# A change to a kernel

A Trainium2 kernel in raw Bass. Each change is traced through the code before it is run; then its result is given, and at the end why.

## The kernel

This version passes the check below. Parts that the changes do not touch are left out, as marked.

~~~python
# ... lines 1 to 7 stand in the diff
    ALU, ACT, AX = mybir.AluOpType, mybir.ActivationFunctionType, mybir.AxisListType
    N, F = x.shape
    E = src.shape[0]
    L = conv_wT.shape[0]
    G = 3 * F
    HID = l1_w1T.shape[1]
    P = 128
    GP = 125
    PM = GP // 16 * 16
    T = N // GP
    assert T * GP == N and (N + P - 1) // P == T
    FT = N // P
    LR = N - FT * P
    rows = lambda t: min(P, N - t * P)
    NG = (N + 2 * P - 1) // (2 * P)
    FG = N // (2 * P)
    TL = 2 * NG
    rows2 = lambda u: min(P, (N - 2 * P * (u // 2) - u % 2 + 1) // 2)
# ... lines 26 to 51 stand in the diff
    MAGIC = 12582912.0
    TC = 4
    CH = [(t, min(TC, T - t)) for t in range(0, T, TC)]
    NC = len(CH)
    width = lambda c: min(TC * P, N - TC * P * c)
    CU = [(TC * c, min(TC, TL - TC * c)) for c in range(NC)]
    parts = lambda c: [(CU[c][0], CU[c][1], P)] if rows2(CU[c][0]) == P else [
        (u, 1, rows2(u)) for u in range(CU[c][0], CU[c][0] + CU[c][1])]
# ... lines 60 to 67 stand in the diff
        def sb(name, shape, dt):
            return ctx.enter_context(nc.sbuf_tensor(name, shape, dt))
        def sem(name):
            return ctx.enter_context(nc.semaphore(name))
# ... lines 72 to 82 left out
        AT = sb("AT", [128, T * DP + 256 * NG - DP], FP8)
        CT = sb("CT", [128, NG * SC * 2], FP8)
        HT = sb("HT", [128, N], F32)
        H16 = sb("H16", [128, 2, TL, 2, F], F16)
        AT3 = AT[:, 0:T * DP].rearrange("p (t d) -> p t d", t=T)
# ... lines 88 to 90 left out
        tail16 = sb("tail16", [128, 128], F16)
        ident = sb("ident", [128, 128], F32)
        ident16 = sb("ident16", [128, 128], F16)
        comb = sb("comb", [128, 2, G], F32)
        whh = sb("whh", [128, G], F32)
        aggS = sb("aggS", [128, TC * P], F32)
        rS = sb("rS", [128, TC * P], F32)
        zS = sb("zS", [128, TC * P], F32)
        nS = sb("nS", [128, TC * P], F32)
        bias = sb("bias", [128, 16], F32)
        dec1 = sb("dec1", [128, F], F32)
        dec2 = sb("dec2", [128, F], F32)
        dec2b = sb("dec2b", [128, F], F32)
        yS = sb("yS", [128, TC * F], F32)
        deg = sb("deg", [128, T], F32)
# ... lines 106 to 109 left out
        mv = sb("mv", [128, TL, 2], F32)
        lnsc = sb("lnsc", [128, TL], F32)
        chk = sb("chk", [128, 4], F32)
        flag_f = sb("flag_f", [1, 4], F32)
        flag = sb("flag", [1, 1], I32)
        mhalf = sb("mhalf", [128, TL], F32)
        lnb = sb("lnb", [128, TL], F32)
# ... lines 117 to 123 stand in the diff
            n = size
            for s in shape[1:]:
                n *= s
            v = carve(CT, o[0], shape, dt)
            o[0] += (n + 31) // 32 * 32
            return v
        samp_i = early([GP, NS, RL], I32)
        samp = early([GP, NS], F32)
        row_len = early([GP, 1], F32)
        wtop = early([GP, KW * PW], F32)
        full = early([GP, KW * PW], F32)
        part = early([GP, KW * PW], F32)
        wtop_p = early([PW, KW], F32)
        inrow = early([PW, KW, NS], F32)
# ... lines 138 to 153 stand in the diff
        wih = early([128, G], F32)
        combS = early([128, L, G], F32)
        assert o[0] <= NG * SC * 2, o[0]
# ... lines 157 to 165 left out
        w1 = late([128, HID], F32)
# ... lines 167 to 191 left out
        gb2 = spare(1, [128, 1], F32)
# ... lines 193 to 226 stand in the diff
        sum_ready = sem("sum_ready"); sum_copied = sem("sum_copied"); hidden_product = sem("hidden_product")
        reset_product = sem("reset_product"); update_product = sem("update_product")
        input_product = sem("input_product"); reset_gate = sem("reset_gate"); update_gate = sem("update_gate")
        new_gate = sem("new_gate"); reset_hidden = sem("reset_hidden"); new_input = sem("new_input")
        state_ready = sem("state_ready"); state_hi = sem("state_hi")
        state_lo = sem("state_lo")
        degree_summed = sem("degree_summed"); small_set = sem("small_set")
        tail_doubled = sem("tail_doubled"); tail_cleared = sem("tail_cleared"); columns_moved = sem("columns_moved")
# ... lines 235 to 268 left out
        def general_vector(dve):
            n = [0]
            def link(ins):
                n[0] += 1
                ins.then_inc(general_chain, 1)
                dve.wait_ge(general_chain, n[0])
# ... lines 275 to 282 left out
            def edges(first, to, frm, fi, ti):
                with dve.Fori(0, T) as k:
                    dve.wait_ge(gedges_loaded, (first + k + 1) * 32)
                    dve.sem_inc(general_tick, 1)
                    with dve.Fori(0, EC) as i:
# ... lines 288 to 290 left out
                        else:
                            b = dve.value_load(ebuf[0:1, fi, bass.ds(i, 1)], min_val=0, max_val=N - 1)
                            ins = nc.vector.tensor_tensor(to[:, bass.ds(a, 1)], to[:, bass.ds(a, 1)],
# ... lines 294 to 422 left out
        def general_scalar(act):
            def normalized(k):
                act.wait_ge(gnorm_ready, k + 1)
                if k:
                    act.wait_ge(gnormal_transposed, NC)
                for t in range(T):
                    nc.scalar.activation(gU[:, t, :], gX[:, t, :], ACT.Relu, bias=lnb[0:GP, t:t + 1],
                                         scale=lnsc[0:GP, t:t + 1]).then_inc(gtile_normalized, 1)
                for c, (t0, nt) in enumerate(CH):
                    act.wait_ge(gnormal_transposed, k * NC + c + 1)
                    nc.scalar.activation(gB[:, t0 * GP:(t0 + nt) * GP], PS[TB][:, 0:nt * GP], ACT.Copy).then_inc(gnormal_copied, 1)
# ... lines 434 to 452 left out
            for c, (t0, nt) in enumerate(CH):
                act.wait_ge(gdec1_product, c + 1)
                nc.scalar.activation(gB[:, t0 * GP:(t0 + nt) * GP], PS[RB][:, 0:nt * GP], ACT.Relu,
                                     bias=bias[:, B_D1:B_D1 + 1]).then_inc(gdec1_relu, 1)
                act.wait_ge(gdec2_biased, c + 1)
                nc.scalar.activation(yS[0:GP, 0:nt * F], yS[0:GP, 0:nt * F], ACT.Sigmoid).then_inc(gsigmoid_ready, 1)
                act.wait_ge(ginput2_ready, c + 1)
            normalized(1)
            for c, (t0, nt) in enumerate(CH):
                act.wait_ge(gexpand_product, c + 1)
                for k in range(HID // F):
                    nc.scalar.activation((gH1, gH2)[k][:, t0 * GP:(t0 + nt) * GP], PS[RB + k][:, 0:nt * GP], ACT.Relu,
                                         bias=bias[:, B_L1 + k:B_L1 + k + 1]).then_inc(gexpand_relu, 1)
        @block.sync
        def _(sp):
# ... lines 468 to 495 stand in the diff
                                       in_=AT[0:n, t * DP:t * DP + 256 * NG].bitcast(BF16)).then_inc(columns_moved, 16)
            order = [FT] + list(range(FT))
# ... lines 498 to 549 left out
            with sp.If(sp.value_load(flag[0:1, 0:1], min_val=0, max_val=1000) > 0):
# ... lines 551 to 572 left out
                                 gX[:, t0:t0 + nt, :]).then_inc(goutput_stored, 16)
# ... lines 574 to 628 stand in the diff
                pool.wait_ge(input2_hi, c + 1)
# ... lines 630 to 633 left out
            for c, (t0, nt) in enumerate(CU):
                pool.wait_ge(variances_ready, len(NORMS) + 2 + c)
                pool.tensor_tensor(lnsc[0:P, t0:t0 + nt], mv[0:P, t0:t0 + nt, 1], mhalf[0:P, 0:nt], ALU.pow
                                   ).then_inc(roots_ready, 1)
# ... lines 638 to 654 left out
        def _(dve):
            n = [0]
            def link(ins):
                n[0] += 1
                ins.then_inc(vector_chain, 1)
                dve.wait_ge(vector_chain, n[0])
            dve.wait_ge(samples_loaded, 32)
# ... lines 662 to 664 left out
            nc.vector.scalar_tensor_tensor(part, wtop, samp[:, 0:1], full, ALU.is_lt, ALU.subtract).then_inc(compares_ready, 1)
            dve.wait_ge(window_starts, 3)
            dve.wait_ge(samples_counted, 1)
# ... lines 668 to 675 stand in the diff
                link(last)
# ... lines 677 to 722 stand in the diff
                    j = u0 - CU[c][0]
                    y = yS[0:k, j * F:(j + nu) * F].rearrange("p (t f) -> p t f", t=nu)
                    last = nc.vector.tensor_tensor(y, PS[CB][0:k, j * F:(j + nu) * F].rearrange("p (t f) -> p t f", t=nu),
                                                   dec2b[0:k, :].unsqueeze(1).to_broadcast([k, nu, F]), ALU.add)
                last.then_inc(dec2_biased, 1)
            def decoded(c):
                if c == 0:
                    dve.wait_ge(x_reloaded, 48)
# ... lines 731 to 872 left out
            with dve.If(dve.value_load(flag[0:1, 0:1], min_val=0, max_val=1000) > 0):
# ... lines 874 to 880 stand in the diff
                ks = slice(k * PW, (k + 1) * PW)
# ... lines 882 to 940 stand in the diff
                                                   HT[:, (t0 + j) * P:(t0 + j) * P + k], ident[:, :])
                    last.then_inc(encoded_transposed, 1)
            def aggregate(bank, w, n0, l, ready=None, between=None):
# ... lines 944 to 969 left out
            def gates(l, q, c):
# ... lines 971 to 981 stand in the diff
                    pe.wait_ge(comb_loaded[l % 2], 16 * (l // 2 + 1))
                nc.tensor.matmul(PS[RB][:, 0:w], cl[:, 0:F], aggS[:, 0:w], start=False, stop=True).then_inc(reset_product, 1)
                nc.tensor.matmul(PS[ZB][:, 0:w], cl[:, F:2 * F], aggS[:, 0:w], start=False, stop=True).then_inc(update_product, 1)
                pe.wait_ge(new_input, q) if q else None
                nc.tensor.matmul(PS[IB][:, 0:w], cl[:, 2 * F:G], aggS[:, 0:w], start=True, stop=True).then_inc(input_product, 1)
            def decode1(c):
                n0, w = CH[c][0] * P, width(c)
# ... lines 989 to 991 left out
                nc.tensor.matmul(PS[TB][:, 0:w], dec1[:, :], HT[:, n0:n0 + w], start=True, stop=True).then_inc(dec1_product, 1)
# ... lines 993 to 1003 left out
            def permute_scales():
                pe.wait_ge(roots_ready, len(NORMS) + 1)
# ... lines 1006 to 1016 left out
            def aggregate_part(q, g):
# ... lines 1018 to 1033 stand in the diff
                    aggregate_part(*PART[b])
            pe.wait_ge(ident16_set, 1)
            for l in range(L):
                for c in range(NC):
                    q = l * NC + c
                    if AHEAD <= q:
                        n0, w = CH[c][0] * P, width(c)
# ... lines 1041 to 1046 left out
                        aggregate(agg_bank(q), w, n0, l, ready=ready, between=between).then_inc(sum_ready, 1)
# ... lines 1048 to 1155 left out
        def _(act):
            def decode_sig(c):
                act.wait_ge(dec2_biased, c + 1)
                for u0, nu, k in parts(c):
                    y = yS[0:k, (u0 - CU[c][0]) * F:(u0 - CU[c][0] + nu) * F]
                    last = nc.scalar.activation(y, y, ACT.Sigmoid)
                last.then_inc(sigmoid_ready, 1)
# ... lines 1163 to 1170 stand in the diff
                k = rows(t)
                nc.scalar.activation(junk[0:k, :], AT3[0:k, t, 0:N], ACT.Copy, saturate=False,
                                     accum_out=deg[0:k, t:t + 1]).then_inc(degree_summed, 1)
# ... lines 1174 to 1180 left out
            def second_input(c):
# ... lines 1182 to 1185 left out
                for t in range(t0, t0 + nt):
                    k = rows2(t)
# ... lines 1188 to 1246 stand in the diff
                for c in range(NC + 2):
# ... lines 1248 to 1301 left out
            for c in range(1, NC + 2):
                if c <= NC:
                    w = width(c - 1)
                    for k in range(HID // F):
# ... lines 1306 to 1308 left out
                        nc.scalar.activation((rS, zS)[k][:, 0:w], PS[RB + k][:, 0:w], ACT.Relu,
                                             bias=bias[:, B_L1 + k:B_L1 + k + 1]).then_inc(expand_relu, 1)
                if c >= 1 and c <= NC:
# ... lines 1312 to 1314 left out
                    for j in range(nt):
                        k = rows2(t0 + j)
                        last = nc.scalar.activation(Z16[0:k, t0 + j, 0, :], PS[IB][0:k, j * F:j * F + F], ACT.Copy,
                                                    scale=dinvs[0:k, t0 + j:t0 + j + 1])
                    last.then_inc(projected_hi, 1)
            for c in range(NC):
# ... lines 1321 to 1324 left out
                nc.scalar.activation(aggS[:, 0:w], PS[AGG[c % 2]][:, 0:w], ACT.Copy, scale=1.0 / S0
                                     ).then_inc(sum2_copied, 1)
# ... lines 1327 to 1333 stand in the diff
    a = {k: np.asarray(v) for k, v in inputs.items()}
    g = lambda n: a['L0_gnn_' + n]
    f = lambda n: a['L1_gnn_' + n]
# ... lines 1337 to 1343 stand in the diff
        'gru_wihT': c(g('gru_wih').T), 'gru_whhT': c(g('gru_whh').T),
        'gru_bih': c(g('gru_bih').reshape(3, H).T), 'gru_bhh': c(g('gru_bhh').reshape(3, H).T),
        'dec_w1T': c(g('dec_w1').T), 'dec_b1': c(g('dec_b1').reshape(-1, 1)),
# ... lines 1347 to 1350 left out
def kernel(**inputs):
# ... lines 1352 to 1357 left out
    args = [nc.dram_tensor(f"in_{n}", arrays[n].shape, mybir.dt.from_np(arrays[n].dtype),
                           kind="ExternalInput").ap() for n in _IN]
# ... lines 1360 to 1363 left out
~~~

## The check

Each version is built for the chip and then run in the instruction-level simulator with its race detector on. The run must end, and the outputs must be finite and agree with the reference within bounds. A version can fail by a data race, a semaphore race, a deadlock, NaN or inf, wrong values, a read of memory that it has not written, or a refusal by the build. The simulator fills memory that was never written with NaN and refuses most reads of bytes that still belong to an earlier tile. The race detector takes semaphore waits and drains, with what follows from them, as order. Queue order serves between TensorE's matmuls and transposes, except in the row-tile case below; on another engine it does not order a compute instruction's write after an earlier compute instruction's read, whatever the distance. It also counts as data races, when nothing orders them, two engines on one PSUM bank and 32-partition quadrant, reads included; two matmuls from different row tiles of one tiling mode into one bank and quadrant; and two Pool instructions in which different Q7 cores both read or both write the same 16 partitions, the cores being counted from each operand's start partition. A wait on an engine's compute instruction covers its earlier compute instructions. Most reads of SBUF or PSUM bytes last written under another tensor's name are refused, padding included.

## Change 1, to the kernel above

~~~diff
--- before.py
+++ after.py
@@ -1,7 +1,7 @@
 import concourse.bass as bass
 from concourse import mybir
 from contextlib import ExitStack
-def gnn_kernel(nc, x, src, dst, enc_w1T, enc_b1, enc_w2T, enc_b2, conv_wT, gru_wihT, gru_whhT,
+def gnn_kernel(nc, x, src, dst, edges, enc_w1T, enc_b1, enc_w2T, enc_b2, conv_wT, gru_wihT, gru_whhT,
                gru_bih, gru_bhh, dec_w1T, dec_b1, dec_w2T, dec_b2, l1_w1T, l1_b1, l1_w2T, l1_b2, out):
     F32, F16, BF16, I32 = mybir.dt.float32, mybir.dt.float16, mybir.dt.bfloat16, mybir.dt.int32
     FP8 = mybir.dt.float8e3
@@ -26,26 +26,25 @@
     nodes = lambda u, n0=0: slice(2 * P * (u // 2) + u % 2 - n0, 2 * P * (u // 2) + u % 2 - n0 + 2 * rows2(u) - 1, 2)
     SC = FT * P + 64
     assert LR <= 64 and FG * 2 == FT
-    W = 4
-    KW = 7
-    PW = 112
-    assert KW * PW * W >= N
-    DP = (N + W - 1) // W * W
-    NW = DP // W
-    RL = 17
+    W = 5
+    KW = 5
+    PW = 128
+    NW = N // W
+    DP = N + 3
+    assert NW * W == N and KW * PW >= NW
+    RL = 5
     NR = E // RL
     assert NR * RL == E
     SL = 128
-    TR = (E - SL) // RL + 2
-    TM = (TR - 1) // 16 * 16
     NS = NR // GP
     assert NS * GP == NR
-    J = 14
-    GW = [5, 5, 4]
-    NBT = KW * PW // J
+    J = 16
+    GW = J // 2
+    NBT = (NW + J - 1) // J
     BL = 4
-    BANKS = 3
-    assert sum(GW) == J and PW % J == 0 and NBT % BL == 0 and BL * len(GW) % BANKS == 0
+    assert PW % J == 0
+    groups = lambda b: [min(GW, NW - b * J - GW * g) for g in range(2) if NW - b * J - GW * g > 0]
+    NGR = sum(len(groups(b)) for b in range(NBT))
     TOP = 4096.0
     assert TOP > KW * PW * W
     LIMIT = 1000.0
@@ -60,8 +59,6 @@
     NORMS = [(0, 4), (4, NC)]
     S0 = 64.0
     S1 = 1024.0
-    src_t, dst_t = src.tensor, dst.tensor
-    table = nc.dram_tensor("edge_table", (TR, 2 * SL), I32, kind="Internal").ap()
     comb_dram = nc.dram_tensor("comb_scratch", (L, F, G), F32, kind="Internal").ap()
     ctx = ExitStack()
     with ctx:
@@ -117,7 +114,8 @@
         X32 = H16[:, 1, :, :, :].rearrange("p t h f -> p (t h f)").bitcast(F32).rearrange("p (t f) -> p t f", t=TL)
         S16 = yS[:, :].bitcast(F16).rearrange("p (h n) -> p h n", h=2)
         (B_R, B_Z, B_HN, B_IN, B_E1, B_E2, B_D1, B_L1) = range(8)
-        PS = [ctx.enter_context(nc.psum_tensor(f"PS{i}", [128, 512], F32)) for i in range(8)]
+        PSA = ctx.enter_context(nc.psum_tensor("PSA", [128, 8, 512], F32))
+        PS = [PSA[:, i, :] for i in range(8)]
         o = [0]
         def early(shape, dt):
             size = {F32: 4, I32: 4, F16: 2, BF16: 2}[dt]
@@ -138,16 +136,16 @@
         wstart1 = early([PW, KW], F32)
         cnt = early([PW, KW], F32)
         idx = early([PW, KW], I32)
-        Gt = early([PW, KW, 2 * SL], I32)
+        Gt = early([PW, KW, 2 * SL], I32).rearrange("p k (s h) -> p k s h", h=2)
         tf = early([PW, KW, SL], F32)
         pf = early([PW, KW, SL], F32)
         kf = early([PW, KW, SL], F32)
-        pT = early([SL, KW * PW], BF16)
-        kT = early([SL, KW * PW], BF16)
+        pkT = early([SL, 2, KW * PW], BF16)
+        pT, kT = pkT[:, 0, :], pkT[:, 1, :]
         iotaP = early([SL, 128, 2], BF16)
         iotaK = early([SL, W * T, 2], BF16)
-        ohP = [early([SL, J // 2, 128, 2], BF16) for _ in range(BL)]
-        ohK = [early([SL, J // 2, W * T, 2], BF16) for _ in range(BL)]
+        ohP = [early([SL, GW, 128, 2], BF16) for _ in range(BL)]
+        ohK = [early([SL, GW, W * T, 2], BF16) for _ in range(BL)]
         enc1 = early([128, F], F32)
         enc2 = early([128, F], F32)
         convT = early([128, L, F], F32)
@@ -193,34 +191,37 @@
         assert gp[0] <= T * DP and gp[1] <= NG * SC * 2
         AGG, RB, ZB, NB, IB, TB, CB = (0, 1), 2, 3, 4, 5, 6, 7
         AHEAD = 4
-        ENC = 4 * (NC + 1)
-        COMB = [ENC + 2 * l for l in range(L)]
-        PART = {4 * g + 10: (0, g) for g in range(NC - 1)}
-        PART.update({ENC + n: cg for n, cg in enumerate(
-            [(1, 0), (1, 1), (0, NC - 1)] + [(1, g) for g in range(2, NC)]
-            + [(c, g) for c in range(2, AHEAD) for g in range(NC)])})
+        ENC = 2
+        KEYS_AT = range(1, KW)
+        PART = {16: (0, 4), 18: (0, 5), 20: (0, 6)}
+        PART.update({8 + 2 * g: (0, g) for g in range(4)})
+        PART.update({17: (1, 0), 19: (1, 1)})
+        PART.update({19 + g: (1, g) for g in range(2, NC)})
+        PART.update({26 + g: (2, g) for g in range(NC)})
+        PART.update({33 + g: (3, g) for g in range(NC)})
+        COMB = [18 + l for l in range(L)]
         assert max(PART) < NBT and len(PART) == AHEAD * NC
-        EA, EC1, EC2, EB = 1, 6, 7, 0
-        WBANK = (RB, ZB, NB)
-        agg_bank = lambda q: PS[(IB, TB, CB)[q] if q < AHEAD - 1 else AGG[q % 2]]
-        table_loaded = sem("table_loaded"); samples_loaded = sem("samples_loaded")
+        KEYB, EA, EB, EC2 = 0, 6, 1, 7
+        agg_bank = lambda q: PS[(0, TB, 1, CB)[q] if q < AHEAD else AGG[q % 2]]
+        filled = lambda w: 2 * ((w + J * W - 1) // (J * W))
+        samples_loaded = sem("samples_loaded")
         row_len_set = sem("row_len_set"); window_starts = sem("window_starts")
         compares_ready = sem("compares_ready"); samples_counted = sem("samples_counted")
         rows_found = sem("rows_found")
-        rows_gathered = [sem(f"rows_gathered{k}") for k in range(KW)]
+        edges_gathered = [sem(f"edges_gathered{k}") for k in range(KW)]
         keys_ready = sem("keys_ready"); keys_transposed = sem("keys_transposed")
         keys_copied = sem("keys_copied"); onehot_iotas = sem("onehot_iotas")
         onehots_ready = sem("onehots_ready"); windows_counted = sem("windows_counted")
         window_bank_free = sem("window_bank_free")
         ident_set = sem("ident_set"); ident16_set = sem("ident16_set"); gate_biases = sem("gate_biases")
         mhalf_set = sem("mhalf_set"); weights_loaded = sem("weights_loaded")
-        weights2_loaded = sem("weights2_loaded"); x_loaded = sem("x_loaded"); x_reloaded = sem("x_reloaded")
+        weights2_loaded = sem("weights2_loaded"); x_loaded = [sem("x_loaded0"), sem("x_loaded1")]; x_reloaded = sem("x_reloaded")
         late_ones_set = sem("late_ones_set")
         variances_ready = sem("variances_ready"); roots_ready = sem("roots_ready")
         tile_normalized = sem("tile_normalized"); scales2_ready = sem("scales2_ready")
         x_transposed = sem("x_transposed"); x_copied = sem("x_copied"); enc1_product = sem("enc1_product")
         enc1_relu = sem("enc1_relu"); enc2_product = sem("enc2_product"); state_encoded = sem("state_encoded")
-        encoded_transposed = sem("encoded_transposed"); encoded_copied = sem("encoded_copied")
+        encoded_transposed = sem("encoded_transposed")
         encoded_hi = sem("encoded_hi"); encoded_lo = sem("encoded_lo")
         comb_product = sem("comb_product"); comb_copied = sem("comb_copied"); comb_stored = sem("comb_stored")
         comb_loaded = [sem("comb_loaded0"), sem("comb_loaded1")]
@@ -468,28 +469,18 @@
             dsts = dst.rearrange("(p a b) -> p a b", p=GP, a=NS)
             sp.dma_start(samp_i[0:PM], dsts[0:PM]).then_inc(samples_loaded, 16)
             sp.dma_start(samp_i[PM:GP], dsts[PM:GP]).then_inc(samples_loaded, 16)
-            for h, t in enumerate((src_t, dst_t)):
-                sp.dma_start(table[0:TM, h * SL:(h + 1) * SL], bass.AP(t, 0, [[RL, TM], [1, SL]])
-                             ).then_inc(table_loaded, 16)
-                sp.dma_start(table[TM:TR - 1, h * SL:(h + 1) * SL], bass.AP(t, TM * RL, [[RL, TR - 1 - TM], [1, SL]])
-                             ).then_inc(table_loaded, 16)
-                sp.dma_start(table[TR - 1:TR, h * SL:(h + 1) * SL], bass.AP(t, E - SL, [[SL, 1], [1, SL]])
-                             ).then_inc(table_loaded, 16)
-            sp.dma_start(X32[:, 0:FT, :], x[0:FT * P, :].rearrange("(t p) f -> p t f", p=P)).then_inc(x_loaded, 16)
+            t1 = CH[NORMS[1][0]][0]
+            x_tiles = x[0:FT * P, :].rearrange("(t p) f -> p t f", p=P)
+            sp.dma_start(X32[:, 0:t1, :], x_tiles[:, 0:t1, :]).then_inc(x_loaded[0], 16)
+            sp.dma_start(X32[:, t1:FT, :], x_tiles[:, t1:FT, :]).then_inc(x_loaded[1], 16)
             for p0, p1 in ((0, LR // 16 * 16), (LR // 16 * 16, LR)):
-                sp.dma_start(X32[p0:p1, FT, :], x[FT * P + p0:FT * P + p1, :]).then_inc(x_loaded, 16)
-            for d, v in ((enc1, enc_w1T), (enc2, enc_w2T), (convT, conv_wT.rearrange("l k m -> k l m")),
-                         (wih, gru_wihT), (whh[:, :], gru_whhT),
-                         (bias[:, 4:5], enc_b1), (bias[:, 5:6], enc_b2), (bias[:, 6:7], dec_b1),
-                         (bias[:, 7:9], l1_b1), (bias[:, 9:12], gru_bih), (bias[:, 12:15], gru_bhh),
-                         (dec1[:, :], dec_w1T), (dec2[:, :], dec_w2T), (dec2b[:, :], dec_b2.to_broadcast([128, F]))):
-                sp.dma_start(d, v).then_inc(weights_loaded, 16)
+                sp.dma_start(X32[p0:p1, FT, :], x[FT * P + p0:FT * P + p1, :]).then_inc(x_loaded[1], 16)
             sp.wait_ge(comb_copied, L)
             sp.dma_start(comb_dram.rearrange("l k m -> k l m"), combS).then_inc(comb_stored, 16)
             sp.wait_ge(comb_stored, 16)
             for l in range(2):
                 sp.dma_start(comb[:, l, :], comb_dram[l, :, :]).then_inc(comb_loaded[l], 16)
-            sp.wait_ge(window_bank_free, BANKS + NBT * len(GW))
+            sp.wait_ge(window_bank_free, NGR)
             def columns(t):
                 n = P if t < FT else 64
                 sp.dma_start_transpose(out=CTP[:, :, t * P:t * P + n],
@@ -574,55 +565,38 @@
                 sp.wait_ge(goutput_stored, 16 * NC)
         @block.gpsimd
         def _(pool):
-            pool.memset(mhalf[:, :], -0.5).then_inc(mhalf_set, 1)
-            pool.memset(mv[:, :, :], 1.0).then_inc(small_set, 1)
-            pool.memset(deg[:, :], 0.0).then_inc(small_set, 1)
-            pool.memset(tail16[:, :], 0.0).then_inc(small_set, 1)
-            pool.memset(H16[:, 0, FT, :, :], 0.0).then_inc(tail_cleared, 1)
-            pool.memset(AT[:, T * DP:T * DP + 256 * NG - DP], 0.0).then_inc(small_set, 1)
             pool.iota(wtop, [[-W, KW * PW]], base=int(TOP), channel_multiplier=0,
                       allow_small_or_imprecise_dtypes=True).then_inc(window_starts, 1)
-            pool.memset(row_len, float(NS)).then_inc(row_len_set, 1)
+            pool.memset(row_len, float(RL * NS)).then_inc(row_len_set, 1)
             pool.iota(wtop_p, [[-W * PW, KW]], base=int(TOP), channel_multiplier=-W,
                       allow_small_or_imprecise_dtypes=True).then_inc(window_starts, 1)
+            pool.memset(mhalf[:, :], -0.5).then_inc(mhalf_set, 1)
             pool.memset(ident[:, :], 0.0).then_inc(ident_set, 1)
             pool.wait_ge(ident_set, 1)
             pool.affine_select(out=ident[:, :], in_=ident[:, :], compare_op=ALU.not_equal, fill=1.0,
                                base=0, pattern=[[-1, 128]], channel_multiplier=1).then_inc(ident_set, 1)
             pool.iota(wstart1, [[W * PW, KW]], base=-1, channel_multiplier=W,
                       allow_small_or_imprecise_dtypes=True).then_inc(window_starts, 1)
-            pool.wait_ge(compares_ready, 1)
             pool.iota(iotaP, [[1, 128], [0, 2]], base=0, channel_multiplier=0,
                       allow_small_or_imprecise_dtypes=True).then_inc(onehot_iotas, 1)
             pool.iota(iotaK, [[1, W * T], [0, 2]], base=1, channel_multiplier=0,
                       allow_small_or_imprecise_dtypes=True).then_inc(onehot_iotas, 1)
+            pool.memset(mv[:, :, :], 1.0).then_inc(small_set, 1)
             pool.wait_ge(rows_found, 1)
-            pool.wait_ge(table_loaded, 96)
             for k in range(KW):
-                pool.indirect_dma_start(out=Gt[:, k, :], out_offset=None, in_=table[:, :],
+                pool.indirect_dma_start(out=Gt[:, k, :, :].rearrange("p s h -> p (s h)"), out_offset=None, in_=edges[:, :],
                                         in_offset=bass.IndirectOffsetOnAxis(ap=idx[:, k:k + 1], axis=0)
-                                        ).then_inc(rows_gathered[k], 16)
+                                        ).then_inc(edges_gathered[k], 16)
             pool.wait_ge(mhalf_set, 1)
             for n, (c0, c1) in enumerate(NORMS):
                 t0, t1 = CH[c0][0], CH[c1 - 1][0] + CH[c1 - 1][1]
                 pool.wait_ge(variances_ready, n + 1)
                 pool.tensor_tensor(lnsc[0:P, t0:t1], mv[0:P, t0:t1, 1], mhalf[0:P, t0:t1], ALU.pow).then_inc(roots_ready, 1)
-                pool.wait_ge(roots_ready, n + 1)
-                for t in range(t0, t1):
-                    k = rows(t)
-                    pool.tensor_scalar(X32[0:k, t, :], X32[0:k, t, :], mv[0:k, t, 0:1], lnsc[0:k, t:t + 1],
-                                       ALU.subtract, ALU.mult).then_inc(tile_normalized, 1)
-            for c, (t0, nt) in enumerate(CH):
-                k = rows(t0)
-                if c == NC - 1:
-                    pool.wait_ge(tail_cleared, 1)
-                pool.wait_ge(encoded_copied, c + 1)
-                pool.tensor_copy(H16[0:k, 0, t0:t0 + nt, 0, :],
-                                 yS[0:k, 0:nt * F].rearrange("p (t f) -> p t f", t=nt)).then_inc(encoded_hi, 1)
-                pool.wait_ge(encoded_hi, c + 1)
-                pool.tensor_tensor(H16[0:k, 0, t0:t0 + nt, 1, :],
-                                   yS[0:k, 0:nt * F].rearrange("p (t f) -> p t f", t=nt),
-                                   H16[0:k, 0, t0:t0 + nt, 0, :], ALU.subtract).then_inc(encoded_lo, 1)
+            pool.memset(deg[:, :], 0.0).then_inc(small_set, 1)
+            pool.memset(tail16[:, :], 0.0).then_inc(small_set, 1)
+            pool.memset(AT[:, T * DP:T * DP + 256 * NG - DP], 0.0).then_inc(small_set, 1)
+            pool.memset(AT3[:, :, N:DP], 0.0).then_inc(small_set, 1)
+            pool.memset(H16[:, 0, FT, :, :], 0.0).then_inc(tail_cleared, 1)
             pool.wait_ge(variances_ready, len(NORMS) + 1)
             pool.tensor_tensor(dinv[0:P, :], deg[0:P, :], mhalf[0:P, 0:T], ALU.pow).then_inc(roots_ready, 1)
             def low_half(c):
@@ -668,8 +642,9 @@
             link(nc.vector.tensor_tensor(inrow, PS[0][0:PW, 0:KW * NS].rearrange("p (k n) -> p k n", k=KW),
                                          wtop_p.unsqueeze(2).to_broadcast([PW, KW, NS]), ALU.is_gt))
             link(nc.vector.tensor_reduce(cnt, inrow, AX.X, ALU.add))
-            link(nc.vector.scalar_tensor_tensor(cnt, PS[1][0:PW, 0:KW], -1.0, cnt, ALU.add, ALU.add))
-            nc.vector.tensor_scalar(idx, cnt, 0.0, float(TR - 1), ALU.max, ALU.min).then_inc(rows_found, 1)
+            link(nc.vector.scalar_tensor_tensor(cnt, cnt, float(RL), PS[1][0:PW, 0:KW], ALU.mult, ALU.add))
+            link(nc.vector.tensor_scalar(cnt, cnt, -float(RL), 0.0, ALU.add, ALU.max))
+            nc.vector.tensor_scalar(idx, cnt, float(E - SL), None, ALU.min).then_inc(rows_found, 1)
             def norm_stats(t0, t1, of):
                 for t in range(t0, t1):
                     last = nc.vector.bn_stats(stat[0:of(t), t - t0, :], X32[0:of(t), t, :])
@@ -677,46 +652,74 @@
                 for t in range(t0, t1):
                     last = nc.vector.bn_aggr(mv[0:of(t), t, :], stat[0:of(t), t - t0, :])
                 link(last)
-            def first_norm(c0, c1):
+            def first_norm(n):
+                c0, c1 = NORMS[n]
+                dve.wait_ge(x_loaded[n], (16, 48)[n])
                 for t0, nt in CH[c0:c1]:
                     norm_stats(t0, t0 + nt, rows)
                 t0, t1 = CH[c0][0], CH[c1 - 1][0] + CH[c1 - 1][1]
                 nc.vector.tensor_scalar(mv[0:P, t0:t1, 1], mv[0:P, t0:t1, 1], 1e-5, None, ALU.add).then_inc(variances_ready, 1)
-            dve.wait_ge(x_loaded, 48)
-            dve.wait_ge(small_set, 4)
-            first_norm(*NORMS[0])
-            for k in range(KW):
-                dve.wait_ge(rows_gathered[k], 16)
-            sr, ds = Gt[:, :, 0:SL], Gt[:, :, SL:2 * SL]
-            link(nc.vector.tensor_scalar(tf, sr, -(P - 1) / 2.0, 1.0 / P, ALU.add, ALU.mult))
-            link(nc.vector.tensor_scalar(tf, tf, MAGIC, MAGIC, ALU.add, ALU.subtract))
-            link(nc.vector.scalar_tensor_tensor(pf, tf, -float(P), sr, ALU.mult, ALU.add))
-            for k in range(KW):
-                last = nc.vector.tensor_scalar(kf[:, k, :], ds[:, k, :], wstart1[:, k:k + 1], None, ALU.subtract)
-            link(last)
-            link(nc.vector.scalar_tensor_tensor(tf, tf, float(W), kf, ALU.mult, ALU.add))
-            link(nc.vector.scalar_tensor_tensor(tf, kf, 1.0, tf, ALU.is_ge, ALU.mult))
-            nc.vector.scalar_tensor_tensor(kf, kf, float(W), tf, ALU.is_le, ALU.mult).then_inc(keys_ready, 1)
+            def keys(k):
+                dve.wait_ge(edges_gathered[k], 16)
+                sr, ds = Gt[:, k, :, 0], Gt[:, k, :, 1]
+                t_, p_, k_ = tf[:, k, :], pf[:, k, :], kf[:, k, :]
+                nc.vector.tensor_scalar(k_, ds, wstart1[:, k:k + 1], None, ALU.subtract)
+                link(nc.vector.tensor_scalar(t_, sr, -(P - 1) / 2.0, 1.0 / P, ALU.add, ALU.mult))
+                link(nc.vector.tensor_scalar(t_, t_, MAGIC, MAGIC, ALU.add, ALU.subtract))
+                nc.vector.scalar_tensor_tensor(p_, t_, -float(P), sr, ALU.mult, ALU.add)
+                link(nc.vector.scalar_tensor_tensor(t_, t_, float(W), k_, ALU.mult, ALU.add))
+                link(nc.vector.scalar_tensor_tensor(t_, k_, 1.0, t_, ALU.is_ge, ALU.mult))
+                nc.vector.scalar_tensor_tensor(k_, k_, float(W), t_, ALU.is_le, ALU.mult).then_inc(keys_ready, 1)
+            def onehots(b):
+                if b % (PW // J) == 0:
+                    dve.wait_ge(keys_copied, b // (PW // J) + 1)
+                if b >= BL:
+                    dve.wait_ge(windows_counted, 2 * (b - BL + 1))
+                for oh, io, v, n_ in ((ohP[b % BL], iotaP, pT, 128), (ohK[b % BL], iotaK, kT, W * T)):
+                    pairs = v[:, b * J:(b + 1) * J].rearrange("p (a b) -> p a b", b=2)
+                    last = nc.vector.tensor_tensor(oh, io.unsqueeze(1).to_broadcast([SL, GW, n_, 2]),
+                                                   pairs.unsqueeze(2).to_broadcast([SL, GW, n_, 2]), ALU.is_equal)
+                last.then_inc(onehots_ready, 1)
+            def normalized(s):
+                t0, nt = CH[s]
+                dve.wait_ge(roots_ready, 1 if s < NORMS[1][0] else 2)
+                for t in range(t0, t0 + nt):
+                    k = rows(t)
+                    last = nc.vector.tensor_scalar(X32[0:k, t, :], X32[0:k, t, :], mv[0:k, t, 0:1], lnsc[0:k, t:t + 1],
+                                                   ALU.subtract, ALU.mult)
+                last.then_inc(tile_normalized, 1)
+            def copied(s):
+                w = width(s)
+                dve.wait_ge(x_transposed, s + 1)
+                if s >= 1:
+                    dve.wait_ge(enc1_product, s)
+                nc.vector.tensor_scalar(aggS[:, 0:w], PS[EA][:, 0:w], 0.0, None, ALU.max).then_inc(x_copied, 1)
+            def low_encoded(s):
+                t0, nt = CH[s]
+                k = rows(t0)
+                dve.wait_ge(encoded_hi, s + 1)
+                nc.vector.scalar_tensor_tensor(
+                    H16[0:k, 0, t0:t0 + nt, 1, :], PS[EB][0:k, 0:nt * F].rearrange("p (t f) -> p t f", t=nt), S0,
+                    H16[0:k, 0, t0:t0 + nt, 0, :], ALU.mult, ALU.subtract).then_inc(encoded_lo, 1)
+            dve.wait_ge(small_set, 1)
+            first_norm(0)
+            keys(0)
+            dve.wait_ge(onehot_iotas, 2)
+            for b in range(NBT):
+                onehots(b)
+                if b in KEYS_AT:
+                    keys(b)
+                if b == 1:
+                    first_norm(1)
+                off = b - ENC
+                if off >= -2 and off % 2 == 0 and (off + 2) // 2 < NC:
+                    normalized((off + 2) // 2)
+                if off >= 1 and off % 2 == 1 and (off - 1) // 2 < NC:
+                    copied((off - 1) // 2)
+                if off >= 5 and off % 2 == 1 and (off - 5) // 2 < NC:
+                    low_encoded((off - 5) // 2)
             dve.wait_ge(ident_set, 2)
             nc.vector.tensor_copy(ident16[:, :], ident[:, :]).then_inc(ident16_set, 1)
-            for cs in NORMS[1:]:
-                first_norm(*cs)
-            dve.wait_ge(keys_transposed, 1)
-            for v, b in ((pT, 0), (kT, 2)):
-                nc.vector.tensor_copy(v[:, 0:4 * PW], PS[b][0:SL, 0:4 * PW])
-                last = nc.vector.tensor_copy(v[:, 4 * PW:KW * PW], PS[b + 1][0:SL, 0:(KW - 4) * PW])
-            link(last)
-            dve.sem_inc(keys_copied, 1)
-            dve.wait_ge(onehot_iotas, 2)
-            with dve.Fori(0, NBT // BL) as i:
-                for k in range(BL):
-                    dve.wait_ge(windows_counted, i * (BL * len(GW)) + (k + 1) * len(GW))
-                    for oh, io, v, n_ in ((ohP[k], iotaP, pT, 128), (ohK[k], iotaK, kT, W * T)):
-                        keys = v[:, bass.ds(i * (BL * J) + k * J, J)].rearrange("p (a b) -> p a b", b=2)
-                        last = nc.vector.tensor_tensor(
-                            oh, io.unsqueeze(1).to_broadcast([SL, J // 2, n_, 2]),
-                            keys.unsqueeze(2).to_broadcast([SL, J // 2, n_, 2]), ALU.is_equal)
-                    last.then_inc(onehots_ready, 1)
             def decoder_bias(c):
                 dve.wait_ge(dec2_product, c + 1)
                 for u0, nu, k in parts(c):
@@ -874,7 +877,6 @@
                 general_vector(dve)
         @block.tensor
         def _(pe):
-            pe.sem_inc(windows_counted, BL * len(GW))
             pe.wait_ge(row_len_set, 1)
             pe.wait_ge(compares_ready, 1)
             for k in range(KW):
@@ -882,59 +884,59 @@
                 nc.tensor.matmul(PS[0][0:PW, k * NS:(k + 1) * NS], part[:, ks], samp, start=True, stop=True)
                 last = nc.tensor.matmul(PS[1][0:PW, k:k + 1], full[:, ks], row_len, start=True, stop=True)
             last.then_inc(samples_counted, 1)
-            pe.wait_ge(keys_ready, 1)
-            pe.wait_ge(ident_set, 2)
-            for b, v in ((0, pf), (2, kf)):
-                for k in range(KW):
-                    last = nc.tensor.transpose(PS[b + k // 4][0:SL, (k % 4) * PW:(k % 4) * PW + PW],
-                                               v[:, k, :], ident[0:PW, 0:PW])
-            last.then_inc(keys_transposed, 1)
+            def transposed_keys(k):
+                if k == 0:
+                    pe.wait_ge(ident_set, 2)
+                pe.wait_ge(keys_ready, k + 1)
+                if k >= 1:
+                    pe.wait_ge(keys_copied, k)
+                for h, v in enumerate((pf, kf)):
+                    last = nc.tensor.transpose(PS[KEYB][0:SL, h * PW:(h + 1) * PW], v[:, k, :], ident[0:PW, 0:PW])
+                last.then_inc(keys_transposed, 1)
             def windows(b):
                 pe.wait_ge(onehots_ready, b + 1)
-                j = 0
-                for g, gw in enumerate(GW):
-                    n = b * len(GW) + g
-                    pe.wait_ge(window_bank_free, n + 1)
+                for g, gw in enumerate(groups(b)):
+                    n = 2 * b + g
+                    if n >= 2:
+                        pe.wait_ge(window_bank_free, n - 1)
                     for w in range(gw):
-                        last = nc.tensor.matmul(PS[WBANK[n % BANKS]][:, w * W * T:(w + 1) * W * T],
+                        j = GW * g + w
+                        last = nc.tensor.matmul(PS[2 + 2 * g + w // 4][:, (w % 4) * 128:(w % 4) * 128 + W * T],
                                                 ohP[b % BL][:, j // 2, :, j % 2], ohK[b % BL][:, j // 2, :, j % 2],
                                                 start=True, stop=True)
-                        j += 1
                     last.then_inc(windows_counted, 1)
             def combine(l):
-                pe.wait_ge(encoded_copied, NC)
+                pe.wait_ge(state_encoded, NC)
                 if l >= 1:
                     pe.wait_ge(comb_copied, l)
-                nc.tensor.matmul(PS[EB][:, 0:G], convT[:, l, :], wih, start=True, stop=True).then_inc(comb_product, 1)
-            def encoder(s, part):
-                if part == 0 and s < NC:
+                nc.tensor.matmul(PS[EC2][:, 0:G], convT[:, l, :], wih, start=True, stop=True).then_inc(comb_product, 1)
+            def encoder(off):
+                s, w = off // 2, width(min(off // 2, NC - 1))
+                if off % 2 == 0 and s < NC:
                     t0, nt = CH[s]
-                    pe.wait_ge(tile_normalized, t0 + nt)
+                    pe.wait_ge(tile_normalized, s + 1)
                     if s >= 1:
-                        pe.wait_ge(x_copied, s)
+                        pe.wait_ge(enc1_relu, s)
                     k = rows(t0)
                     for j in range(nt):
                         last = nc.tensor.transpose(PS[EA][:, j * P:j * P + k], X32[0:k, t0 + j, :], ident[0:k, 0:k])
                     last.then_inc(x_transposed, 1)
-                if part == 1 and s >= 1:
-                    w = width(s - 1)
+                if off % 2 == 0 and s >= 1:
+                    w1 = width(s - 1)
                     pe.wait_ge(enc1_relu, s)
                     if s >= 2:
                         pe.wait_ge(state_encoded, s - 1)
-                    nc.tensor.matmul(PS[EC2][:, 0:w], enc2, rS[:, 0:w], start=True, stop=True).then_inc(enc2_product, 1)
-                if part == 2 and s < NC:
-                    w = width(s)
+                    nc.tensor.matmul(PS[EC2][:, 0:w1], enc2, rS[:, 0:w1], start=True, stop=True).then_inc(enc2_product, 1)
+                if off % 2 == 1 and s < NC:
                     pe.wait_ge(x_copied, s + 1)
                     if s == 0:
                         pe.wait_ge(weights_loaded, 14 * 16)
-                    else:
-                        pe.wait_ge(enc1_relu, s)
-                    nc.tensor.matmul(PS[EC1][:, 0:w], enc1, aggS[:, 0:w], start=True, stop=True).then_inc(enc1_product, 1)
-                if part == 3 and s >= 1:
+                    nc.tensor.matmul(PS[EA][:, 0:w], enc1, aggS[:, 0:w], start=True, stop=True).then_inc(enc1_product, 1)
+                if off % 2 == 1 and s >= 1:
                     t0, nt = CH[s - 1]
                     pe.wait_ge(state_encoded, s)
                     if s >= 2:
-                        pe.wait_ge(encoded_copied, s - 1)
+                        pe.wait_ge(encoded_lo, s - 1)
                     k = rows(t0)
                     for j in range(nt):
                         last = nc.tensor.transpose(PS[EB][0:k, j * F:(j + 1) * F],
@@ -971,11 +973,11 @@
                 n0, w = CH[c][0] * P, width(c)
                 H = HT[:, n0:n0 + w]
                 cl = comb[:, l % 2, :]
-                pe.wait_ge(reset_gate, q) if q else pe.wait_ge(window_bank_free, NBT * len(GW) + 1)
+                pe.wait_ge(reset_gate, q) if q else pe.wait_ge(window_bank_free, NGR)
                 nc.tensor.matmul(PS[RB][:, 0:w], whh[:, 0:F], H, start=True, stop=False)
-                pe.wait_ge(update_gate, q) if q else pe.wait_ge(window_bank_free, NBT * len(GW) + 2)
+                pe.wait_ge(update_gate, q) if q else pe.wait_ge(window_bank_free, NGR)
                 nc.tensor.matmul(PS[ZB][:, 0:w], whh[:, F:2 * F], H, start=True, stop=False)
-                pe.wait_ge(reset_hidden, q) if q else pe.wait_ge(window_bank_free, NBT * len(GW) + 3)
+                pe.wait_ge(reset_hidden, q) if q else pe.wait_ge(window_bank_free, NGR)
                 nc.tensor.matmul(PS[NB][:, 0:w], whh[:, 2 * F:G], H, start=True, stop=True).then_inc(hidden_product, 1)
                 pe.wait_ge(sum_copied, q + 1)
                 if c == 0:
@@ -1018,16 +1020,29 @@
                 pe.wait_ge(encoded_lo, g + 1)
                 t0, nt = CH[g]
                 n0, w = CH[q][0] * P, width(q)
+                if g == 0:
+                    pe.wait_ge(window_bank_free, filled(n0 + w))
+                if g == 0 and q == 0:
+                    pe.wait_ge(keys_copied, KW)
+                if g == 0 and q == 1:
+                    pe.wait_ge(enc1_relu, NC)
+                if g == 0 and q == 2:
+                    pe.wait_ge(encoded_lo, NC)
+                if g == 0 and q == 3:
+                    pe.wait_ge(comb_copied, L)
                 for t in range(t0, t0 + nt):
                     for h in range(2):
                         last = nc.tensor.matmul(agg_bank(q)[:, 0:w], H16[:, 0, t, h, :], AT3[:, t, n0:n0 + w],
                                                 start=(t == 0 and h == 0), stop=(t == T - 1 and h == 1))
                 if g == NC - 1:
                     last.then_inc(sum_ready, 1)
+            transposed_keys(0)
             for b in range(NBT):
                 windows(b)
-                if b < ENC:
-                    encoder(*divmod(b, 4))
+                if b - 1 in KEYS_AT:
+                    transposed_keys(b - 1)
+                if 0 <= b - ENC < 2 * (NC + 1):
+                    encoder(b - ENC)
                 if b in COMB:
                     combine(COMB.index(b))
                 if b in PART:
@@ -1163,8 +1178,8 @@
             ndeg = [0]
             def degree(t):
                 if ndeg[0] == 0:
-                    act.wait_ge(small_set, 4)
-                    act.wait_ge(window_bank_free, BANKS + NBT * len(GW))
+                    act.wait_ge(small_set, 5)
+                    act.wait_ge(window_bank_free, NGR)
                 else:
                     act.wait_ge(degree_summed, ndeg[0])
                 ndeg[0] += 1
@@ -1188,59 +1203,67 @@
                     nc.scalar.activation(U32[0:k, t, :], X32[0:k, t, :], ACT.Relu, bias=lnb[0:k, t:t + 1],
                                          scale=lnsc[0:k, t:t + 1]).then_inc(input2_ready, 1)
             def windows(b):
-                for g in range(len(GW)):
-                    n = b * len(GW) + g
-                    w0 = b * J + sum(GW[:g])
-                    gw = min(GW[g], NW - w0)
-                    act.wait_ge(windows_counted, BL * len(GW) + n + 1)
+                for g, gw in enumerate(groups(b)):
+                    w0 = b * J + g * GW
+                    act.wait_ge(windows_counted, 2 * b + g + 1)
+                    counts = PSA[0:P, 2 + 2 * g:4 + 2 * g, :].rearrange("p b (w c) -> p (b w) c", c=128)
                     nc.scalar.activation(
                         AT3[0:P, :, w0 * W:(w0 + gw) * W].rearrange("p t (w d) -> p w t d", w=gw),
-                        PS[WBANK[n % BANKS]][0:P, 0:gw * W * T].rearrange("p (w t d) -> p w t d", w=gw, t=T),
+                        counts[:, 0:gw, 0:W * T].rearrange("p w (t d) -> p w t d", t=T),
                         ACT.Copy, saturate=False).then_inc(window_bank_free, 1)
-            def encoder(s, part):
-                if part == 0 and s < NC:
-                    w = width(s)
-                    act.wait_ge(x_transposed, s + 1)
-                    if s >= 1:
-                        act.wait_ge(enc1_product, s)
-                    nc.scalar.activation(aggS[:, 0:w], PS[EA][:, 0:w], ACT.Relu).then_inc(x_copied, 1)
-                if part == 1 and s >= 1:
-                    n0, w = CH[s - 1][0] * P, width(s - 1)
-                    act.wait_ge(enc2_product, s)
-                    nc.scalar.activation(HT[:, n0:n0 + w], PS[EC2][:, 0:w], ACT.Identity, bias=bias[:, B_E2:B_E2 + 1]
-                                         ).then_inc(state_encoded, 1)
-                if part == 2 and s < NC:
+            def copied_keys(k):
+                act.wait_ge(keys_transposed, k + 1)
+                nc.scalar.activation(pkT[:, :, k * PW:(k + 1) * PW],
+                                     PS[KEYB][0:SL, 0:2 * PW].rearrange("p (h w) -> p h w", h=2), ACT.Copy
+                                     ).then_inc(keys_copied, 1)
+            def encoder(off):
+                s = off // 2
+                if off % 2 == 1 and s < NC:
                     w = width(s)
                     act.wait_ge(enc1_product, s + 1)
                     if s == 0:
                         act.wait_ge(weights_loaded, 14 * 16)
                     else:
                         act.wait_ge(enc2_product, s)
-                    nc.scalar.activation(rS[:, 0:w], PS[EC1][:, 0:w], ACT.Relu, bias=bias[:, B_E1:B_E1 + 1]
+                    nc.scalar.activation(rS[:, 0:w], PS[EA][:, 0:w], ACT.Relu, bias=bias[:, B_E1:B_E1 + 1]
                                          ).then_inc(enc1_relu, 1)
-                if part == 3 and s >= 1:
+                if off % 2 == 0 and s >= 1:
+                    n0, w = CH[s - 1][0] * P, width(s - 1)
+                    act.wait_ge(enc2_product, s)
+                    nc.scalar.activation(HT[:, n0:n0 + w], PS[EC2][:, 0:w], ACT.Identity, bias=bias[:, B_E2:B_E2 + 1]
+                                         ).then_inc(state_encoded, 1)
+                if off % 2 == 1 and s >= 1:
                     t0, nt = CH[s - 1]
+                    k = rows(t0)
                     act.wait_ge(encoded_transposed, s)
-                    if s >= 2:
-                        act.wait_ge(encoded_lo, s - 1)
-                    k = rows(t0)
-                    nc.scalar.activation(yS[0:k, 0:nt * F], PS[EB][0:k, 0:nt * F], ACT.Copy, scale=S0).then_inc(encoded_copied, 1)
-            act.wait_ge(keys_copied, 1)
-            act.sem_inc(window_bank_free, BANKS)
+                    if s == NC:
+                        act.wait_ge(tail_cleared, 1)
+                    nc.scalar.activation(H16[0:k, 0, t0:t0 + nt, 0, :],
+                                         PS[EB][0:k, 0:nt * F].rearrange("p (t f) -> p t f", t=nt),
+                                         ACT.Copy, scale=S0).then_inc(encoded_hi, 1)
             def aggregated(q):
                 w = width(q % NC)
                 act.wait_ge(sum_ready, q + 1)
                 if q >= 1:
                     act.wait_ge(input_product, q)
                 nc.scalar.activation(aggS[:, 0:w], agg_bank(q)[:, 0:w], ACT.Copy, scale=1.0 / S0).then_inc(sum_copied, 1)
+            for d, v in ((enc1, enc_w1T), (enc2, enc_w2T), (convT, conv_wT.rearrange("l k m -> k l m")),
+                         (wih, gru_wihT), (whh[:, :], gru_whhT),
+                         (bias[:, 4:5], enc_b1), (bias[:, 5:6], enc_b2), (bias[:, 6:7], dec_b1),
+                         (bias[:, 7:9], l1_b1), (bias[:, 9:12], gru_bih), (bias[:, 12:15], gru_bhh),
+                         (dec1[:, :], dec_w1T), (dec2[:, :], dec_w2T), (dec2b[:, :], dec_b2.to_broadcast([128, F]))):
+                act.dma_start(d, v).then_inc(weights_loaded, 16)
+            copied_keys(0)
             for b in range(NBT):
                 windows(b)
-                if b < ENC:
-                    encoder(*divmod(b, 4))
+                if b - 1 in KEYS_AT:
+                    copied_keys(b - 1)
+                if 0 <= b - ENC < 2 * (NC + 1):
+                    encoder(b - ENC)
                 if b in COMB:
                     act.wait_ge(comb_product, COMB.index(b) + 1)
-                    nc.scalar.activation(combS[:, COMB.index(b), :], PS[EB][:, 0:G], ACT.Copy).then_inc(comb_copied, 1)
-                if b == ENC + 4:
+                    nc.scalar.activation(combS[:, COMB.index(b), :], PS[EC2][:, 0:G], ACT.Copy).then_inc(comb_copied, 1)
+                if b == max(t for t in PART if PART[t][0] == 0) + 1:
                     aggregated(0)
             act.wait_ge(gate_biases, 1)
             for l in range(L):
@@ -1327,7 +1350,7 @@
             act.wait_ge(flag_ready, 1)
             with act.If(act.value_load(flag[0:1, 0:1], min_val=0, max_val=1000) > 0):
                 general_scalar(act)
-_IN = ['x', 'src', 'dst', 'enc_w1T', 'enc_b1', 'enc_w2T', 'enc_b2', 'conv_wT', 'gru_wihT', 'gru_whhT',
+_IN = ['x', 'src', 'dst', 'edges', 'enc_w1T', 'enc_b1', 'enc_w2T', 'enc_b2', 'conv_wT', 'gru_wihT', 'gru_whhT',
        'gru_bih', 'gru_bhh', 'dec_w1T', 'dec_b1', 'dec_w2T', 'dec_b2', 'l1_w1T', 'l1_b1', 'l1_w2T', 'l1_b2']
 def layout(inputs):
     import numpy as np
@@ -1337,7 +1360,7 @@
     c = np.ascontiguousarray
     H = g('gru_whh').shape[1]
     return {
-        'x': c(a['x']), 'src': c(a['src']), 'dst': c(a['dst']),
+        'x': c(a['x']), 'src': c(a['src']), 'dst': c(a['dst']), 'edges': np.stack([a['src'], a['dst']], axis=1),
         'enc_w1T': c(g('enc_w1').T), 'enc_b1': c(g('enc_b1').reshape(-1, 1)),
         'enc_w2T': c(g('enc_w2').T), 'enc_b2': c(g('enc_b2').reshape(-1, 1)),
         'conv_wT': c(g('conv_w').transpose(0, 2, 1)),
~~~

### Trace

Step 1. The diff, hunk by hunk.
- Signature, `_IN`, `layout`: new input `edges`, src and dst interleaved, shape (E, 2).
- Constants: W 4→5, KW 7→5, PW 112→128, RL 17→5, J 14→16; DP and NBT have new formulas, `groups` and NGR are new.
- `edge_table` is gone. `PS` becomes views of one tensor `PSA`. `Gt` is interleaved, `pkT` is joined, and the one-hot tiles grow.
- Schedule tables and banks: KEYB 0, EA 6, EB 1, EC2 7, windows in banks 2-5. Semaphores are renamed, and `x_loaded` becomes a list.
- SP: the table DMAs leave, x comes in two parts, and the wait on `window_bank_free` is NGR.
- Pool: the memsets of deg, tail16, AT's tail and H16's tail move after the norms, a pad memset is new, and normalizing and splitting leave.
- DVE: idx arithmetic, `keys(k)`, `onehots(b)`, `normalized`, `copied`, `low_encoded`.
- PE: per-k key transposes, two-bank groups, a two-phase encoder, and waits in `aggregate_part`.
- ACT: copies over two banks, `copied_keys`, the encoder, weight DMAs, small_set 5.

Step 2. Sizes. T odd (FT even), LR = 128 - 3T ≤ 64, a PART table of seven groups and NW ≤ KW*PW = 640 give T = 25, N = 3125, FT = 24, NC = 7. Then NW = 625, DP = 3128 (unchanged), NBT = 40, `groups(39)` = [1] and NGR = 79. E is not printed. 17 edges per node would give E = 53125 and NS = 85, so KW*NS = 425 columns, inside a bank.

Step 3. Does the early area fit? The limit is NG*SC*2 = 13*3136*2 = 81536 bytes. With F = 128, in order: 1728 + 352 + 32 + 7680 + 32 + 1728 + 96 + 5120 + 7680 + 2560 + 1024 + 16384 + 16000 + 1024 + 1536 = 62976, plus 2048 per layer. The old sum by the same count is 62272. The old assert allows L up to 9, and L = 9 now gives 81408, which still fits.

Step 4. Is the window start right? `cnt*RL + PS[1]`, with row_len RL*NS, counts sampled edges below the start. Subtracting RL, clamping at 0, then taking the minimum with E-SL gives an edge row, and the last gather of 128 pairs ends at E. Gt holds pairs, so `[..., 0]` is src and `[..., 1]` is dst. Keys run 1..125 against iotaK base 1. Whether the builder accepts 256 elements per index from a two-column source is not printed.

Step 5. DVE `keys(k)`, taken instruction by instruction for k = 0:
- (a) k_ = ds - wstart1, not linked.
- (b) `link(... t_, sr ...)`: writes t_, and the wait covers (a) too.
- (c) `link(nc.vector.tensor_scalar(t_, t_, MAGIC, MAGIC, ...))`: t_ is final.
- (d) `nc.vector.scalar_tensor_tensor(p_, t_, -float(P), sr, ALU.mult, ALU.add)`: reads t_, with no link and no increment.
- (e) `link(nc.vector.scalar_tensor_tensor(t_, t_, float(W), k_, ALU.mult, ALU.add))`: writes t_.
- (f), (g): the preceding write is linked each time.

Is (e)'s write ordered after (d)'s read of the same `tf[:, k, :]`? The link of (e) waits after (e) is issued, and the last wait before it is the one on (c). Nothing stands between (d) and (e). The check states that queue order on an engine other than TensorE does not order a write after an earlier read, at any distance. The removed code had `link(...)` on the pf instruction and a further link after the kf loop before tf was rewritten; both are gone. The bytes are 512 per partition on all 128 partitions, the same for both instructions. The pair stands open for k = 0 and again for k = 1..4. This is a write-after-read race on every run.

Step 6. Window pipeline. At b = 0, PE writes banks 2-3 and 4-5, and `windows_counted` reaches 2. At b = 1 group 0 is n = 2 and waits `window_bank_free` ≥ 1, ACT's read of the same banks. At b = 39, n = 78 waits 77. `onehots(4)` waits 2 and `onehots(39)` waits 72, both reachable. The ACT source merges banks and windows as stride 128, and the output has three free dims.

Step 7. Key bank 0. `transposed_keys(k)` waits `keys_copied` k, and ACT copies at b = k+1. `onehots(8)` waits `keys_copied` 2, which ACT gives at b = 2. No cycle. The DVE's earlier reads of banks 0 and 1 precede `keys_ready` through links and waits.

Step 8. Encoder. For s = 0, DVE normalizes at b = 0, PE transposes at b = 2, DVE copies at b = 3, enc1 and relu follow at b = 3, and enc2 at b = 4. `encoded_hi` comes at b = 5, `encoded_lo` at b = 7 and PART (0,0) at b = 8, which also waits `window_bank_free` ≥ 14, met by b = 6. (0,6) at 20 needs `encoded_lo` 7, given at b = 19. Bank 6 for q = 1 waits for `enc1_relu` 7, bank 1 for q = 2 waits for `encoded_lo` 7, and bank 7 for q = 3 waits for `comb_copied`.

Step 9. Do the moved memsets still precede SP's transposes of AT's tail and pad? SP waits `window_bank_free` 79. ACT passes `tail_cleared` 1 at b = 17, and Pool issues that increment after every `small_set` memset. A wait on a compute instruction covers that engine's earlier compute instructions, so the later ACT increments carry the order to SP.

Step 10. Weighing. Space, window counts, banks and the moved memsets close. The missing link between the read of t_ for p_ and the rewrite of t_ does not, and no schedule supplies an order for it. The values would probably still be right, so the forecast is that the race detector reports a data race on `tf` at the first `keys(0)`. Less likely is a build refusal of the widened gather.

Verdict before the run: it fails with a data race (chance of passing: 8 in 100).

### Result

The version passed the check.

## Why change 1 passed

A near version failed with a data race:

~~~text
PsumBankConflict: PSUM bank conflict (core 0): PE WRITE(PSA) and the earlier Activation READ(PSA) both use PSUM bank 0, partitions 0-31, and nothing orders them: the earlier instruction is Activation instruction #24 and engine PE is only synchronized with Activation instructions through #22.
Prior Instruction I-6836 : ACT Activation out=[dt.bfloat16@CT_set+12992:[[40768, 128], [1, 128]]] in=[dt.float32@PSA_set+384:[[4096, 128], [1, 128]], 0, 1, 0] func=ActivationFunctionType.Copy  update:S[keys_copied]++1
[cut]
~~~

From that version to this one:

~~~diff
--- before.py
+++ after.py
@@ -141,6 +141,6 @@
         pf = early([PW, KW, SL], F32)
         kf = early([PW, KW, SL], F32)
-        pT = early([SL, KW * PW], BF16)
-        kT = early([SL, KW * PW], BF16)
+        pkT = early([SL, 2, KW * PW], BF16)
+        pT, kT = pkT[:, 0, :], pkT[:, 1, :]
         iotaP = early([SL, 128, 2], BF16)
         iotaK = early([SL, W * T, 2], BF16)
@@ -889,9 +889,8 @@
                     pe.wait_ge(ident_set, 2)
                 pe.wait_ge(keys_ready, k + 1)
-                if k >= 2:
-                    pe.wait_ge(keys_copied, k - 1)
+                if k >= 1:
+                    pe.wait_ge(keys_copied, k)
                 for h, v in enumerate((pf, kf)):
-                    last = nc.tensor.transpose(PS[KEYB][0:SL, (2 * (k % 2) + h) * PW:(2 * (k % 2) + h + 1) * PW],
-                                               v[:, k, :], ident[0:PW, 0:PW])
+                    last = nc.tensor.transpose(PS[KEYB][0:SL, h * PW:(h + 1) * PW], v[:, k, :], ident[0:PW, 0:PW])
                 last.then_inc(keys_transposed, 1)
             def windows(b):
@@ -1215,8 +1214,7 @@
             def copied_keys(k):
                 act.wait_ge(keys_transposed, k + 1)
-                for h, v in enumerate((pT, kT)):
-                    last = nc.scalar.activation(v[:, k * PW:(k + 1) * PW],
-                                                PS[KEYB][0:SL, (2 * (k % 2) + h) * PW:(2 * (k % 2) + h + 1) * PW], ACT.Copy)
-                last.then_inc(keys_copied, 1)
+                nc.scalar.activation(pkT[:, :, k * PW:(k + 1) * PW],
+                                     PS[KEYB][0:SL, 0:2 * PW].rearrange("p (h w) -> p h w", h=2), ACT.Copy
+                                     ).then_inc(keys_copied, 1)
             def encoder(off):
                 s = off // 2
~~~

The riskiest place is PSUM bank 0, where PE transposes the keys of each block of `PW` windows and ACT copies them out. The rule, from the check's text and the PSUM skill page, is that two engines conflict per bank and quadrant, even at different columns.

The near version alternated halves of the bank and waited only `keys_copied, k - 1`. The ACT read at `PSA_set+384` is column (2·1+1)·128, the `kT` copy for an odd k, and its output at `CT_set+12992` makes it k = 1. The PE write is the k = 2 transpose: the k = 1 transpose comes before this copy, and from k = 3 on the wait covers it. The k = 2 transpose waits only for the copies of k = 0. At b = 3 `windows(3)` also waits `window_bank_free` 6, which reaches only ACT's `windows(2)`. `copied_keys(1)` comes after that on ACT, which fits "only synchronized … through #22" with the copy as #24.

Here `if k >= 1: pe.wait_ge(keys_copied, k)` makes each transpose wait for every earlier copy, so one pair of columns is enough. The single ACT copy over `pkT` is not what gives the order. Later, `pe.wait_ge(keys_copied, KW)` guards the bank before q = 0 accumulates there.

On a chip. No chip run of this version is shown, and a pass in the simulator leaves that open.

The trace in hindsight. Step 5 went wrong. It took `p_, t_, -float(P), sr` followed by the in-place write of `t_` as a certain race, "on every run". The run reported none. The printed lines do hold no wait between the two, and the check's wording seems to cover the pair. The code and message do not show why it stays silent, so certainty was unwarranted. Step 10 repeated the claim and made it the verdict. The passing version still has this pair. The Vector skill page warns of same-engine reads after writes, not of this write after a read.

Step 7 reached the real risk and quoted the right wait, but gave it no weight and did not ask about sharing the bank. Its "ACT copies at b = k+1" misses k = 0, which is copied before the loop.

Step 3's sizes agree with the message: 24448 + 1280 + 256 = 25984 bytes is 12992 bf16 elements, and the row step 40768 is half of 81536.

To carry over. When a PSUM bank is reused between PE and ACT in alternating halves, count whether the writer's wait covers the newest read of any column in that bank and quadrant, not only of its own half.
